# A change to a kernel

A Trainium2 kernel in Tile for eight cores. Each change is traced through the code before it is run; then its result is given, and at the end why.

## The inputs

From the reference program:

~~~python
kernel_name = 'mk_sandwich_d1_jaxref_r4_9d0476'
~~~

The reference program's inputs, by name, type and shape, before any split over the cores:

~~~text
L0_attn_x: bfloat16 [4, 1024, 256]
L0_attn_W_dq: bfloat16 [64, 256]
L0_attn_W_uq: bfloat16 [256, 64]
L0_attn_W_dkv: bfloat16 [64, 256]
L0_attn_W_uk: bfloat16 [256, 64]
L0_attn_W_uv: bfloat16 [256, 64]
L0_attn_W_o: bfloat16 [256, 256]
L0_ffn_Wg: bfloat16 [256, 8]
L0_ffn_gamma: bfloat16 [8, 256]
L0_ffn_beta: bfloat16 [8, 256]
L0_ffn_W1: bfloat16 [8, 256, 1024]
L0_ffn_b1: bfloat16 [8, 1024]
L0_ffn_W2: bfloat16 [8, 1024, 256]
L0_ffn_b2: bfloat16 [8, 256]
~~~

## The kernel

This version passes the check below. Parts that the changes do not touch are left out, as marked.

~~~python
import itertools
import numpy as np
import ml_dtypes
import concourse.bass as bass
from concourse import mybir
F32 = mybir.dt.float32
BF16 = mybir.dt.bfloat16
F16 = mybir.dt.float16
ALU = mybir.AluOpType
ACTF = mybir.ActivationFunctionType
AX = mybir.AxisListType
def input_shard_spec():
    return {"L0_attn_x": (("core_a", "core_b"), None, None)}
def kernel(tc, ins, outs):
    nc = tc.nc
    out = outs[0]
    x = ins["L0_attn_x"]
    NE, D, FF = 8, 256, 1024
    C = 112
    p_idx = np.arange(128)
    blk_np = np.repeat((p_idx[:, None] // 16 == np.arange(8)[None, :])[:, :, None], 128, axis=2)
    blk_np = blk_np.reshape(128, 1024).astype(np.float16)
    dm = np.zeros((2, 128, 64), np.float32)
    for hh in range(2):
        dm[hh] = np.where(p_idx[:, None] <= 2 * np.arange(64)[None, :] + hh, 0.0, -60000.0)
    dm_np = dm.astype(np.float16)
    tri_np = (p_idx[:, None] < p_idx[None, :]).astype(np.float32)
    pack_np = np.concatenate(
        [tri_np, np.ones((128, 128)), np.tile(np.arange(1, C + 1)[None, :], (128, 1))],
        axis=1,
    ).astype(ml_dtypes.bfloat16)
    dmq_np = np.zeros((2, 128, 1792), np.float32)
    for hh in range(2):
        dmq_np[hh] = np.where(np.arange(1792)[None, :] - 768 <= 2 * p_idx[:, None] + hh, 0.0, -1e30)
    dmq_d = nc.inline_tensor(dmq_np.astype(ml_dtypes.bfloat16), name="c_dmq")
    pack_d = nc.inline_tensor(pack_np, name="c_pack")
    blk_d = nc.inline_tensor(blk_np, name="c_blk")
    dm_d = nc.inline_tensor(dm_np, name="c_dm")
    half = nc.sync.partition_id() % 2
    half_pe = nc.tensor.partition_id() % 2
    with tc.block(schedule_with_timeline_sim=True):
        with (
            tc.sbuf_pool(name="const", bufs=1) as cp,
            tc.sbuf_pool(name="work", bufs=2) as wp,
            tc.sbuf_pool(name="prob", bufs=3) as pp,
            tc.psum_pool(name="ps_s", bufs=2) as ps_s,
            tc.psum_pool(name="ps_o", bufs=1) as ps_o,
            tc.psum_pool(name="ps_m", bufs=1) as ps_m,
            tc.psum_pool(name="ps_f", bufs=2) as ps_f,
        ):
            x_sb = cp.tile([128, 8, 256], BF16, name="x_sb")
            x_own = cp.tile([128, 4, 256], BF16, name="x_own")
            xv = x[0].rearrange("(t p) c -> p t c", p=128)
            nc.sync.dma_start(out=x_sb[:, 0:2, :], in_=xv[:, 0:2, :])
            wdq = cp.tile([64, 256], BF16, name="wdq")
            wdkv = cp.tile([64, 256], BF16, name="wdkv")
            wuq = cp.tile([128, 2, 64], BF16, name="wuq")
            wuk = cp.tile([128, 2, 64], BF16, name="wuk")
            wuv = cp.tile([128, 2, 64], BF16, name="wuv")
            wo = cp.tile([128, 2, 256], BF16, name="wo")
            ident_t = cp.tile([128, 128], BF16, name="ident")
            ident = ident_t[:]
            pack = cp.tile([128, 256 + C], BF16, name="pack")
            tri = pack[:, 0:128]
            ones = pack[:, 128:256]
            iota1 = pack[:, 256 : 256 + C]
            blk = cp.tile([128, 8, 128], F16, name="blk")
            dmask = cp.tile([128, 64], F16, name="dmask")
            xo = x[0].rearrange("(j p h) c -> h p j c", p=128, h=2)
            nc.sync.dma_start(out=wdkv[:], in_=ins["L0_attn_W_dkv"][:])
            nc.sync.dma_start(out=wdq[:], in_=ins["L0_attn_W_dq"][:])
            nc.sync.dma_start(out=wuq[:], in_=ins["L0_attn_W_uq"][:].rearrange("(a p) l -> p a l", p=128))
            nc.sync.dma_start(out=wuk[:], in_=ins["L0_attn_W_uk"][:].rearrange("(a p) l -> p a l", p=128))
            nc.sync.dma_start(out=blk[:], in_=blk_d[:].rearrange("p (i q) -> p i q", i=8))
            nc.sync.dma_start(out=x_sb[:, 2:4, :], in_=xv[:, 2:4, :])
            nc.sync.dma_start(out=dmask[:], in_=dm_d[bass.ds(half, 1), :, :].squeeze(0))
            nc.sync.dma_start(out=wuv[:], in_=ins["L0_attn_W_uv"][:].rearrange("(a p) l -> p a l", p=128))
            nc.sync.dma_start(out=wo[:], in_=ins["L0_attn_W_o"][:].rearrange("(a p) l -> p a l", p=128))
            nhalf = cp.tile([128, 8], F32, name="nhalf")
            nc.gpsimd.memset(nhalf[:], -0.5)
            warm = cp.tile([128, 1], F32, name="warm")
            nc.scalar.activation(warm[:], nhalf[:, 0:1], ACTF.Exp)
            dcol = cp.tile([128, 128], F32, name="dcol")
            nc.gpsimd.iota(
                dcol[:], pattern=[[1, 128]], base=0, channel_multiplier=-1, allow_small_or_imprecise_dtypes=True
            )
            nc.vector.tensor_scalar(ident, dcol[:], 0.0, None, ALU.is_equal)
            wg = cp.tile([128, 2, 8], BF16, name="wg")
            nc.sync.dma_start(out=wg[:], in_=ins["L0_ffn_Wg"][:].rearrange("(a p) e -> p a e", p=128))
            vecs = cp.tile([128, 128], BF16, name="vecs")
            nc.gpsimd.memset(vecs[:], 0.0)
            nc.sync.dma_start(out=vecs[0:16, :], in_=ins["L0_ffn_gamma"][:].rearrange("e (a p) -> (e a) p", p=128))
            nc.sync.dma_start(out=vecs[16:32, :], in_=ins["L0_ffn_beta"][:].rearrange("e (a p) -> (e a) p", p=128))
            nc.sync.dma_start(out=vecs[32:96, :], in_=ins["L0_ffn_b1"][:].rearrange("e (a p) -> (e a) p", p=128))
            b2 = cp.tile([8, 256], BF16, name="b2")
            nc.sync.dma_start(out=b2[:], in_=ins["L0_ffn_b2"][:])
# ... lines 97 to 99 left out
            w1 = cp.tile([128, NE, 2, FF], BF16, name="w1")
            w2 = cp.tile([128, NE, 8, D], BF16, name="w2")
# ... lines 102 to 104 left out
            ident16 = cp.tile([128, 128], F16, name="ident16")
            nc.vector.tensor_scalar(ident16[:], dcol[:], 0.0, None, ALU.is_equal)
            v_aug = cp.tile([128, 8, 16, 17], BF16, name="v_aug")
            nc.gpsimd.memset(v_aug[:, :, :, 16:17], 1.0)
            def rpow(dst, src, eps):
                n = src.shape[-1]
                t = wp.tile([128, 8], F32, name="rp_t")
                nc.vector.tensor_scalar(t[:, 0:n], src, eps, None, ALU.add)
                nc.gpsimd.tensor_tensor(dst, t[:, 0:n], nhalf[:, 0:n], ALU.pow)
            with tc.high_priority(offset=-3000):
                wz = cp.tile([128, 128], BF16, name="wz")
                nc.vector.memset(wz[:], 0.0)
                wu = ps_o.tile([128, 128], F32, name="o")
                for _ in range(100):
                    nc.tensor.matmul(wu[:], lhsT=wz[:], rhs=wz[:], start=True, stop=True)
            wT = cp.tile([128, 2, 128], BF16, name="wT")
            pw = ps_f.tile([128, 2, 128], BF16, tag="f")
            for a in range(2):
                nc.tensor.transpose(pw[:, a, 0:64], wdq[:, a * 128 : (a + 1) * 128], ident[0:64, 0:64])
                nc.tensor.transpose(pw[:, a, 64:128], wdkv[:, a * 128 : (a + 1) * 128], ident[0:64, 0:64])
            nc.scalar.copy(wT[:], pw[:])
            wuqT = cp.tile([64, 2, 128], BF16, name="wuqT")
            pu = ps_f.tile([64, 2, 128], BF16, tag="f")
            for a in range(2):
                nc.tensor.transpose(pu[:, a, :], wuq[:, a, :], ident)
            nc.scalar.copy(wuqT[:], pu[:])
            z16 = cp.tile([64, 64], F16, name="z16")
            pz = ps_m.tile([64, 64], F32, tag="m")
            for a in range(2):
                nc.tensor.matmul(pz[:], lhsT=wuq[:, a, :], rhs=wuk[:, a, :], start=(a == 0), stop=(a == 1))
            nc.scalar.copy(z16[:], pz[:])
            mk = cp.tile([64, 256], F16, name="mk")
            pm = ps_f.tile([64, 256], F32, tag="f")
            nc.tensor.matmul(pm[:], lhsT=z16[:], rhs=wdq[:], start=True, stop=True)
            nc.scalar.copy(mk[:], pm[:])
            woT = cp.tile([128, 2, 256], BF16, name="woT")
            veff = cp.tile([64, 256], F16, name="veff")
            def prep_veff():
                pwo = ps_f.tile([128, 2, 256], BF16, tag="f")
                for a in range(2):
                    for b in range(2):
                        nc.tensor.transpose(pwo[:, a, b * 128 : (b + 1) * 128], wo[:, b, a * 128 : (a + 1) * 128], ident)
                nc.scalar.copy(woT[:], pwo[:])
                pv = ps_m.tile([64, 256], F32, tag="m")
                for a in range(2):
                    nc.tensor.matmul(pv[:], lhsT=wuv[:, a, :], rhs=woT[:, a, :], start=(a == 0), stop=(a == 1))
                nc.scalar.copy(veff[:], pv[:])
            vecT = cp.tile([128, 96], F32, name="vecT")
            gbT = cp.tile([128, 2, 2, 8], F32, name="gbT")
            def prep_vecs():
                pvt = ps_f.tile([128, 128], BF16, tag="f")
                nc.tensor.transpose(pvt[:], vecs[:], ident)
                nc.vector.tensor_copy(vecT[:], pvt[:, 0:96])
                nc.gpsimd.tensor_copy(gbT[:], vecT[:, 0:32].rearrange("p (n e a) -> p n a e", n=2, a=2))
            kT = cp.tile([128, 2, 1024], F16, name="kT")
            qm_all = cp.tile([128, 4, 2, 8, 128], F16, name="qm_all")
            def prep(j):
                on_act = nc.scalar.copy
                on_dve = nc.vector.tensor_copy
                early = on_act if j < 2 else on_dve
                h = wp.tile([128, 2, 256], F16, name="h")
                mv = wp.tile([128, 2, 2], F32, name="mv")
                rs = wp.tile([128, 2], F32, name="rs")
                for u in range(2):
                    st = wp.tile([128, 6], F32, name="st")
# ... lines 170 to 172 left out
                if j == 0:
                    for u in range(2):
                        nc.vector.tensor_scalar(
                            h[:, u, :], x_sb[:, 2 * j + u, :], mv[:, u, 0:1], rs[:, u : u + 1], ALU.subtract, ALU.mult
                        )
                else:
                    nmr = wp.tile([128, 2], F32, name="nmr")
                    nc.vector.scalar_tensor_tensor(nmr[:], mv[:, :, 0], -1.0, rs[:], ALU.mult, ALU.mult)
                    for u in range(2):
                        nc.gpsimd.tensor_scalar(
                            h[:, u, :], x_sb[:, 2 * j + u, :], rs[:, u : u + 1], nmr[:, u : u + 1], ALU.mult, ALU.add
                        )
                ph = ps_f.tile([128, 2, 256], F16, tag="f")
                for u in range(2):
                    for a in range(2):
                        nc.tensor.transpose(
                            ph[:, a, u * 128 : (u + 1) * 128], h[:, u, a * 128 : (a + 1) * 128], ident16[:]
                        )
                hT = wp.tile([128, 2, 256], F16, name="hT")
                if j < 2:
                    on_dve(hT[:, 0], ph[:, 0])
                    on_act(hT[:, 1], ph[:, 1])
                else:
                    on_dve(hT[:], ph[:])
                pc = ps_f.tile([64, 256], F32, tag="f")
                for a in range(2):
                    nc.tensor.matmul(pc[:], lhsT=wT[:, a, 64:128], rhs=hT[:, a, :], start=(a == 0), stop=(a == 1))
                pa = ps_m.tile([64, 128], F32, tag="m")
                for a in range(2):
                    own = hT[:, a, :].rearrange("p (q h) -> p q h", h=2)[:, :, bass.ds(half_pe, 1)]
                    nc.tensor.matmul(
                        pa[:], lhsT=wT[:, a, 0:64], rhs=own.rearrange("p q h -> p (q h)"), start=(a == 0), stop=(a == 1)
                    )
                ca = wp.tile([64, 256], F16, name="ca")
                on_dve(ca[:], pc[:])
                aq = wp.tile([64, 128], F16, name="aq")
                early(aq[:], pa[:])
                pq = ps_f.tile([128, 2, 128], F32, tag="f")
                for g in range(2):
                    nc.tensor.matmul(pq[:, g, :], lhsT=wuqT[:, g, :], rhs=aq[:], start=True, stop=True)
                pk = ps_f.tile([128, 2, 256], F32, tag="f")
                for g in range(2):
                    nc.tensor.matmul(pk[:, g, :], lhsT=mk[:, g * 128 : (g + 1) * 128], rhs=ca[:], start=True, stop=True)
                qT = wp.tile([128, 2, 128], F16, name="qT")
                for g in range(2):
                    on_dve(qT[:, g], pq[:, g])
                early(kT[:, 0, j * 256 : (j + 1) * 256], pk[:, 0, :])
                qm = qm_all[:, j]
                for g in range(2):
                    eng = nc.gpsimd if (j > 0 and g == 1) else nc.vector
                    eng.tensor_tensor(
                        qm[:, g], qT[:, g, :].unsqueeze(1).to_broadcast([128, 8, 128]), blk[:], ALU.mult
                    )
                    if g == 0:
                        early(kT[:, 1, j * 256 : (j + 1) * 256], pk[:, 1, :])
                if j == 0:
                    prep_veff()
                pvv = ps_m.tile([128, 2, 256], F32, tag="m")
                for u in range(2):
                    nc.tensor.matmul(pvv[:, u, :], lhsT=ca[:, u * 128 : (u + 1) * 128], rhs=veff[:], start=True, stop=True)
                on_act(v_aug[:, 2 * j : 2 * j + 2, :, 0:16], pvv[:].rearrange("p u (h d) -> p u h d", d=16))
            pend = [cp.tile([128, 16, 128], BF16, name=f"pend{i}") for i in range(2)]
            def attention(j, hook=None):
                qm = qm_all[:, j]
                o = ps_o.tile([128, 16, 17], F32, name="o")
                first = [True]
                chunks = [(kb, g) for kb in range(2 * j + 1) for g in range(2)] + [(2 * j + 1, None)]
                def scores(kb, g):
                    s = ps_s.tile([128, 2, 512], F32, name="s")
                    end = g is None
                    masked = kb >= 2 * j
                    for n in range(2):
                        gg = n if end else g
                        rhs = qm[:, gg, :, 64:128] if end else qm[:, gg, 4 * n : 4 * n + 4, :]
                        nc.tensor.matmul(
                            s[:, n, :],
                            lhsT=kT[:, gg, kb * 128 : (kb + 1) * 128],
                            rhs=rhs,
                            start=True,
                            stop=not masked,
                        )
                        if masked:
                            nh = 8 if end else 4
                            dst = s[:, n, :].rearrange("p (i q) -> p i q", i=nh)[:, :, 0:64]
                            nc.tensor.matmul(
                                dst,
                                lhsT=ident16[:],
                                rhs=dmask[:].unsqueeze(1).to_broadcast([128, nh, 64]),
                                start=False,
                                stop=True,
                            )
                    if not end:
                        p = pp.tile([128, 8, 128], BF16, name="p")
                        nc.scalar.activation(
                            p[:], s[:].rearrange("p a (i q) -> p (a i) q", q=128), ACTF.Exp, scale=0.25
                        )
                    else:
                        p = pend[j % 2]
                        nc.scalar.activation(
                            p[:, :, 64:128], s[:].rearrange("p a (i q) -> p (a i) q", q=64), ACTF.Exp, scale=0.25
                        )
                    return p
                def pvmm(kb, g, p, last):
                    heads = range(16) if g is None else range(8 * g, 8 * g + 8)
                    for n, hd in enumerate(heads):
                        nc.tensor.matmul(
                            o[:, hd, :],
                            lhsT=p[:, n, :],
                            rhs=v_aug[:, kb, hd, :],
                            start=first[0],
                            stop=last,
                            skip_group_check=True,
                        )
                        first[0] = False
                prev = None
                for c in chunks:
                    p = scores(*c)
                    if prev is not None:
                        pvmm(*prev, False)
                    if hook is not None:
                        hook()
                    prev = (*c, p)
                pvmm(*prev, True)
                return o
            x1 = cp.tile([128, 4, 256], F32, name="x1")
            xf = cp.tile([128, 4, 256], F32, name="xf")
            xh = cp.tile([128, 4, 256], F16, name="xh")
            cw16 = cp.tile([128, 4, 8], F16, name="cw16")
            mask = cp.tile([128, 4, 8], BF16, name="mask")
            oh = cp.tile([128, 4, NE, C], BF16, name="oh")
            iota8 = cp.tile([128, 8], F32, name="iota8")
            nc.gpsimd.iota(iota8[:], pattern=[[1, 8]], base=0, channel_multiplier=0, allow_small_or_imprecise_dtypes=True)
            rl_all = cp.tile([128, 4, 16], F32, name="rl_all")
            pos_all = cp.tile([128, 4, 8], BF16, name="pos_all")
            ehalf = cp.tile([128, 3], F32, name="ehalf")
            nc.gpsimd.memset(ehalf[:, 0:2], -0.5)
            nc.gpsimd.memset(ehalf[:, 2:3], 0.5)
            etile = cp.tile([128, 1], F32, name="etile")
            nc.gpsimd.memset(etile[:], float(np.e))
            def at(t, j):
                return t[:, j] if isinstance(j, int) else t[:, bass.ds(j, 1)].squeeze(1)
            def post(j, o, fb=None):
                x1j, xoj = at(x1, j), at(x_own, j)
                if fb is None:
                    rl, xfj, xhj, cwj = rl_all[:, j, :], xf[:, j, :], xh[:, j, :], cw16[:, j, :]
                else:
                    rl, xfj, xhj, cwj = fb
                nc.vector.reciprocal(rl, o[:, :, 16])
                y = wp.tile([128, 16, 16], F32, name="y")
                nc.vector.tensor_tensor(y[:], o[:, :, 0:16], rl.unsqueeze(2).to_broadcast([128, 16, 16]), ALU.mult)
                yf = y[:].rearrange("p h d -> p (h d)")
                st = wp.tile([128, 6], F32, name="st2")
                mv = wp.tile([128, 2], F32, name="mv2")
                rs = wp.tile([128, 1], F32, name="rs2")
                nc.vector.bn_stats(out=st[:], in_=yf)
                nc.vector.bn_aggr(out=mv[:], in_=st[:])
                rpow(rs[:], mv[:, 1:2], 1e-5)
                nc.vector.scalar_tensor_tensor(x1j, yf, rs[:, 0:1], xoj, ALU.mult, ALU.add)
                nsh = wp.tile([128, 1], F32, name="nsh")
                nc.vector.scalar_tensor_tensor(nsh[:], mv[:, 0:1], -1.0, rs[:], ALU.mult, ALU.mult)
                st1 = wp.tile([128, 6], F32, name="st3")
                mv1 = wp.tile([128, 2], F32, name="mv3")
                nc.vector.bn_stats(out=st1[:], in_=x1j)
                nc.vector.bn_aggr(out=mv1[:], in_=st1[:])
                vv = wp.tile([128, 3], F32, name="vv")
                pw3 = wp.tile([128, 3], F32, name="pw3")
                nc.vector.tensor_scalar(
                    vv[:, 1:3], mv1[:, 1:2].to_broadcast([128, 2]), 1.0 + 1e-6, 1e-11, ALU.mult, ALU.add
                )
                nc.vector.tensor_scalar(vv[:, 0:1], mv1[:, 1:2], 1e-5, None, ALU.add)
# ... lines 343 to 345 left out
                rinv = wp.tile([128, 1], F32, name="rinv")
                nc.vector.tensor_tensor(rinv[:], r1, pw3[:, 2:3], ALU.mult)
                nmr = wp.tile([128, 1], F32, name="nmr1")
# ... lines 349 to 351 left out
                px = ps_m.tile([128, 2, 128], F16, tag="m")
                for a in range(2):
                    nc.tensor.transpose(px[:, a, :], xhj[:, a * 128 : (a + 1) * 128], ident16[:])
                xhT = wp.tile([128, 2, 128], F16, name="xhT")
                nc.vector.tensor_copy(xhT[:], px[:])
                pg = ps_m.tile([128, 8], F32, tag="m")
                for a in range(2):
                    nc.tensor.matmul(pg[:], lhsT=xhT[:, a, :], rhs=wg[:, a, :], start=(a == 0), stop=(a == 1))
                top = wp.tile([128, 8], F32, name="top")
                nc.vector.max(out=top[:], in_=pg[:])
                ix = wp.tile([128, 8], mybir.dt.uint32, name="ix")
                nc.vector.max_index(out=ix[:], in_max=top[:], in_values=pg[:])
                ixf = wp.tile([128, 2], F32, name="ixf")
                nc.vector.tensor_copy(ixf[:], ix[:, 0:2])
                m1 = wp.tile([128, 8], F32, name="m1")
# ... lines 367 to 369 left out
                else:
                    msk_t = wp.tile([128, 8], BF16, name="msk_fb")
                    msk = msk_t[:]
                nc.vector.scalar_tensor_tensor(msk, iota8[:], ixf[:, 1:2], m1[:], ALU.is_equal, ALU.add)
                def weights():
                    dlt = wp.tile([128, 1], F32, name="dlt")
                    nc.vector.tensor_scalar(dlt[:], top[:, 1:2], top[:, 0:1], rinv[:, 0:1], ALU.subtract, ALU.mult)
                    ex = wp.tile([128, 1], F32, name="ex")
                    nc.gpsimd.tensor_tensor(ex[:], etile[:], dlt[:], ALU.pow)
                    wts = wp.tile([128, 2], F32, name="wts")
                    nc.vector.tensor_scalar(wts[:, 1:2], ex[:], 1.0, None, ALU.add)
                    nc.vector.reciprocal(wts[:, 0:1], wts[:, 1:2])
                    nc.vector.tensor_tensor(wts[:, 1:2], ex[:], wts[:, 0:1], ALU.mult)
                    m2 = wp.tile([128, 8], F32, name="m2")
                    nc.vector.tensor_scalar(m2[:], iota8[:], ixf[:, 1:2], wts[:, 1:2], ALU.is_equal, ALU.mult)
                    nc.vector.scalar_tensor_tensor(cwj, m1[:], wts[:, 0:1], m2[:], ALU.mult, ALU.add)
# ... lines 386 to 388 left out
                pr = ps_m.tile([128, 8], F32, tag="m")
# ... lines 390 to 402 left out
            acc = cp.tile([128, 4, 256], F32, name="acc")
            outb = cp.tile([128, 4, 256], BF16, name="outb")
            def ffn(j0, late):
                tiles = (j0, j0 + 1)
                def evac_copy(dst, src):
                    if late:
                        nc.scalar.copy(dst, src)
                    else:
                        nc.vector.tensor_copy(dst, src)
                xn = wp.tile([128, 2, NE, C], BF16, name="xn", bufs=1)
                for hf in range(2):
                    for a in range(2):
                        px = ps_f.tile([128, 4, C], F32, tag="f")
# ... lines 416 to 429 left out
                        else:
# ... lines 431 to 434 left out
                            xg = wp.tile([128, 4, C], F32, name="xg")
# ... lines 436 to 438 left out
                oht = wp.tile([128, 2, NE, 128], BF16, name="oht", bufs=2)
                cwT = wp.tile([8, 2, 128], F16, name="cwT")
                pws = ps_f.tile([128, 8], F32, tag="f")
# ... lines 442 to 446 left out
                wsl = wp.tile([128, 8], F32, name="wsl")
                nc.vector.tensor_copy(wsl[0:C, :], pws[0:C, :])
                for n, j in enumerate(tiles):
                    pt = ps_f.tile([128, NE, 128], BF16, tag="f")
# ... lines 451 to 453 left out
                    pct = ps_f.tile([8, 128], F16, tag="f")
                    nc.tensor.transpose(pct[:], cw16[:, j, :], ident16[:])
                    evac_copy(cwT[:, n, :], pct[:])
                    yield
                eo = wp.tile([128, NE, 256], BF16, name="eo", bufs=2)
                if late:
                    late_tiles.extend((xn, wsl, cwT, eo))
                def mm1(e):
                    hT = wp.tile([128, 8, C], BF16, name="hT_ffn", bufs=3)
                    if late or e > 0:
                        pl = ps_s.tile([128, 2, 512], F32, name="s")
                        halves = [pl[:, hf, 0 : 4 * C].rearrange("p (f c) -> p f c", c=C) for hf in range(2)]
                    else:
                        halves = [None, None]
                    for hf in range(2):
                        ph = halves[hf]
                        if ph is None:
                            pht = ps_f.tile([128, 4, C], F32, tag="f")
                            ph = pht[:]
                        for i in range(4):
                            f = 4 * hf + i
                            for a in range(2):
                                nc.tensor.matmul(
                                    ph[:, i, :],
                                    lhsT=w1[:, e, a, f * 128 : (f + 1) * 128],
                                    rhs=xn[:, a, e, :],
                                    start=(a == 0),
                                    stop=(a == 1),
                                )
                        if hf == 0:
                            b1h = vecT[:, 32 + 8 * e : 36 + 8 * e].unsqueeze(2).to_broadcast([128, 4, C])
                            nc.vector.tensor_tensor(hT[:, 0:4, :], ph, b1h, ALU.add)
                            nc.vector.tensor_scalar(hT[:, 0:4, :], hT[:, 0:4, :], 0.0, None, ALU.max)
                        else:
                            for i in range(4):
                                f = 4 + i
                                b1c = vecT[:, 32 + 8 * e + f : 33 + 8 * e + f]
                                nc.scalar.activation(hT[:, f, :], ph[:, i, :], ACTF.Relu, bias=b1c)
                    return hT
                def mm2(e, hT):
                    po = ps_f.tile([128, 256], F32, tag="f")
                    for f in range(8):
                        nc.tensor.matmul(
                            po[0:C, :], lhsT=hT[:, f, :], rhs=w2[:, e, f, :], start=(f == 0), stop=(f == 7)
                        )
                    nc.scalar.activation(eo[0:C, e, :], po[0:C, :], ACTF.Copy, scale=wsl[0:C, e : e + 1])
                hT = mm1(0)
                for e in range(NE):
                    nxt = mm1(e + 1) if e + 1 < NE else None
                    yield
                    mm2(e, hT)
                    hT = nxt
                    yield
                for n, j in enumerate(tiles):
                    py = ps_f.tile([128, 256], F32, tag="f")
                    nc.tensor.matmul(py[:], lhsT=cwT[:, n, :], rhs=b2[:], start=True, stop=False)
                    for e in range(NE):
                        nc.tensor.matmul(
                            py[:], lhsT=oht[0:C, n, e, :], rhs=eo[0:C, e, :], start=False, stop=(e == NE - 1)
                        )
                    nc.vector.tensor_tensor(acc[:, j, :], py[:], xf[:, j, :], ALU.add)
                    yield
            LO, HI = 2.0**-100, 2.0**110
            flag = cp.tile([128, 1], mybir.dt.int32, name="flag")
            late_tiles = []
            def guard():
                ok = wp.tile([128, 96], BF16, name="ok", bufs=1)
                t = wp.tile([128, 64], F32, name="ok_t", bufs=1)
                rl = rl_all[:].rearrange("p j h -> p (j h)")
                nc.vector.tensor_scalar(t[:], rl, 1.0 / HI, None, ALU.is_ge)
                nc.vector.scalar_tensor_tensor(ok[:, 0:64], rl, 1.0 / LO, t[:], ALU.is_le, ALU.mult)
                nc.vector.tensor_scalar(
                    ok[:, 64:96], pos_all[:].rearrange("p j e -> p (j e)"), float(C), None, ALU.is_le
                )
                red = wp.tile([128, 1], BF16, name="ok_red", bufs=1)
                nc.vector.tensor_reduce(red[:], ok[:], AX.X, ALU.min)
                pf = ps_m.tile([128, 1], F32, tag="m")
                nc.tensor.matmul(pf[:], lhsT=ones, rhs=red[:], start=True, stop=True)
                nc.vector.tensor_scalar(flag[:], pf[:], 127.5, None, ALU.is_lt)
                return nc.values_load(flag[0:1, 0:1], min_val=0, max_val=1)
            def fallback():
                dmq = oh[:, 0:2].rearrange("p j e c -> p (j e c)")
                nc.sync.dma_start(out=dmq, in_=dmq_d[bass.ds(half, 1), :, :].squeeze(0))
                sm = x_sb[:].rearrange("p t c -> p (t c)").bitcast(F32)
                p = blk[:].rearrange("p i q -> p (i q)").bitcast(BF16)
                hTf = pend[0][:].rearrange("p (f b) c -> p f (b c)", b=2)[:, :, 0:128]
                qf = qm_all[:].rearrange("p j g i q -> p (j g i) q")
                oS = wp.tile([128, 16, 17], F32, name="oS", bufs=1)
                with tc.For_i(0, 4, 1) as j:
                    with tc.For_i(0, 8, 1) as i:
                        for g in range(2):
                            s = ps_s.tile([128, 1024], F32, name="s")
                            for c0 in (0, 512):
                                nc.tensor.matmul(
                                    s[:, c0 : c0 + 512],
                                    lhsT=qf[:, bass.ds(j * 16 + (g * 8 + i), 1), :].squeeze(1),
                                    rhs=kT[:, g, c0 : c0 + 512],
                                    start=True,
                                    stop=True,
                                )
                            nc.vector.tensor_tensor(sm, s[:], dmq[:, bass.ds(768 - j * 256, 1024)], ALU.add)
                            mx = wp.tile([128, 1], F32, name="mx_fb")
                            nc.vector.tensor_reduce(mx[:], sm, AX.X, ALU.max)
                            nmx = wp.tile([128, 1], F32, name="nmx_fb")
                            nc.vector.tensor_scalar(nmx[:], mx[:], -0.25, None, ALU.mult)
                            nc.scalar.activation(p, sm, ACTF.Exp, bias=nmx[:, 0:1], scale=0.25)
                            ppt = ps_f.tile([128, 8, 128], BF16, tag="f")
                            for b in range(8):
                                nc.tensor.transpose(ppt[:, b, :], p[:, b * 128 : (b + 1) * 128], ident)
                            pT = pp.tile([128, 8, 128], BF16, name="p")
                            nc.vector.tensor_copy(pT[:], ppt[:])
                            oh_ps = ps_m.tile([128, 17], F32, tag="m")
                            for b in range(8):
                                nc.tensor.matmul(
                                    oh_ps[:],
                                    lhsT=pT[:, b, :],
                                    rhs=v_aug[:, b, bass.ds(g * 8 + i, 1), :].squeeze(1),
                                    start=(b == 0),
                                    stop=(b == 7),
                                )
                            nc.vector.tensor_copy(oS[:, bass.ds(g * 8 + i, 1), :].squeeze(1), oh_ps[:])
                    rl = wp.tile([128, 16], F32, name="rl_fb")
                    xff = wp.tile([128, 256], F32, name="fin")
                    xhf = wp.tile([128, 256], F16, name="xh_fb")
                    cwb = wp.tile([128, 8], F16, name="cw_fb")
                    post(j, oS, (rl[:], xff[:], xhf[:], cwb[:]))
                    cwf = wp.tile([128, 8], F32, name="cwf_fb", bufs=1)
                    nc.vector.tensor_copy(cwf[:], cwb[:])
                    pct = ps_m.tile([8, 128], F16, tag="m")
                    nc.tensor.transpose(pct[:], cwb[:], ident16[:])
                    ct = wp.tile([8, 128], F16, name="ct_fb")
                    nc.vector.tensor_copy(ct[:], pct[:])
                    py = ps_f.tile([128, 256], F32, tag="f")
                    nc.tensor.matmul(py[:], lhsT=ct[:], rhs=b2[:], start=True, stop=True)
                    nc.vector.tensor_tensor(at(acc, j), py[:], xff[:], ALU.add)
                    px = ps_m.tile([128, 2, 128], F16, tag="m")
                    for a in range(2):
                        nc.tensor.transpose(px[:, a, :], xhf[:, a * 128 : (a + 1) * 128], ident16[:])
                    xhT = wp.tile([128, 2, 128], F16, name="xhT")
                    nc.vector.tensor_copy(xhT[:], px[:])
                    with tc.For_i(0, NE, 1) as e:
                        xnf = wp.tile([128, 2, 128], BF16, name="xnf")
# ... lines 596 to 601 left out
                        for f in range(8):
                            ph = ps_f.tile([128, 128], F32, tag="f")
# ... lines 604 to 614 left out
                        po = ps_f.tile([128, 256], F32, tag="f")
# ... lines 616 to 629 left out
            def final(j):
                st = wp.tile([128, 6], F32, name="st4")
                mv = wp.tile([128, 2], F32, name="mv4")
                rs = wp.tile([128, 1], F32, name="rs4")
                nc.vector.bn_stats(out=st[:], in_=acc[:, j, :])
                nc.vector.bn_aggr(out=mv[:], in_=st[:])
                rpow(rs[:], mv[:, 1:2], 1e-5)
                t = wp.tile([128, 256], F32, name="fin")
                nc.vector.tensor_scalar(t[:], acc[:, j, :], mv[:, 0:1], None, ALU.subtract)
                nc.vector.scalar_tensor_tensor(outb[:, j, :], t[:], rs[:, 0:1], x1[:, j, :], ALU.mult, ALU.add)
            every = [cp.tile([128, 8, 256], BF16, name=f"every{j}") for j in range(4)]
            def exchange(cc, j):
                cc.remote_dma_broadcast_einops(
                    every[j][:], outb[:, j, :], remote_sem=cc.sems[j], repeat="R p f -> S p R f"
                )
                cc.wait_inc(cc.sems[j], 16, acquire=[every[j][:]])
                eng = nc.sync if j % 2 == 0 else nc.scalar
                eng.dma_start(
                    out=out.rearrange("b (j p h) c -> j p b (h c)", p=128, h=2)[j],
                    in_=every[j][:].rearrange("p (b h) c -> p b (h c)", h=2),
                )
# ... lines 651 to 688 left out
~~~

## The check

Each version is built for the chip and then run in the instruction-level simulator with its race detector on. The run must end, and the outputs must be finite and agree with the reference within bounds. A version can fail by a data race, a semaphore race, a deadlock, NaN or inf, wrong values, a read of memory that it has not written, or a refusal by the build. The simulator fills memory that was never written with NaN and refuses most reads of bytes that still belong to an earlier tile. Tile gives a tile its slot at its first write; tiles of one tag take their slots in the order in which the code first writes them, while other ready work may be reordered; a deadlock over slots is found when the kernel is built. The race detector takes semaphore waits and drains, with what follows from them, as order. Queue order serves between TensorE's matmuls and transposes, except in the row-tile case below; on another engine it does not order a compute instruction's write after an earlier compute instruction's read, whatever the distance. It also counts as data races, when nothing orders them, two engines on one PSUM bank and 32-partition quadrant, reads included; two matmuls from different row tiles of one tiling mode into one bank and quadrant; and two Pool instructions in which different Q7 cores both read or both write the same 16 partitions, the cores being counted from each operand's start partition. A wait on an engine's compute instruction covers its earlier compute instructions. Most reads of SBUF or PSUM bytes last written under another tensor's name are refused, padding included.

## Change 1, to the kernel above

~~~diff
--- before.py
+++ after.py
@@ -18,8 +18,8 @@
     NE, D, FF = 8, 256, 1024
     C = 112
     p_idx = np.arange(128)
-    blk_np = np.repeat((p_idx[:, None] // 16 == np.arange(8)[None, :])[:, :, None], 128, axis=2)
-    blk_np = blk_np.reshape(128, 1024).astype(np.float16)
+    blk_np = np.repeat((p_idx[:, None] % 64 // 16 == np.arange(4)[None, :])[:, :, None], 128, axis=2)
+    blk_np = blk_np.reshape(128, 512).astype(np.float16)
     dm = np.zeros((2, 128, 64), np.float32)
     for hh in range(2):
         dm[hh] = np.where(p_idx[:, None] <= 2 * np.arange(64)[None, :] + hh, 0.0, -60000.0)
@@ -46,7 +46,7 @@
             tc.psum_pool(name="ps_s", bufs=2) as ps_s,
             tc.psum_pool(name="ps_o", bufs=1) as ps_o,
             tc.psum_pool(name="ps_m", bufs=1) as ps_m,
-            tc.psum_pool(name="ps_f", bufs=2) as ps_f,
+            tc.psum_pool(name="ps_f", bufs=1) as ps_f,
         ):
             x_sb = cp.tile([128, 8, 256], BF16, name="x_sb")
             x_own = cp.tile([128, 4, 256], BF16, name="x_own")
@@ -64,14 +64,14 @@
             tri = pack[:, 0:128]
             ones = pack[:, 128:256]
             iota1 = pack[:, 256 : 256 + C]
-            blk = cp.tile([128, 8, 128], F16, name="blk")
+            blk = cp.tile([128, 4, 128], F16, name="blk")
             dmask = cp.tile([128, 64], F16, name="dmask")
             xo = x[0].rearrange("(j p h) c -> h p j c", p=128, h=2)
             nc.sync.dma_start(out=wdkv[:], in_=ins["L0_attn_W_dkv"][:])
             nc.sync.dma_start(out=wdq[:], in_=ins["L0_attn_W_dq"][:])
             nc.sync.dma_start(out=wuq[:], in_=ins["L0_attn_W_uq"][:].rearrange("(a p) l -> p a l", p=128))
             nc.sync.dma_start(out=wuk[:], in_=ins["L0_attn_W_uk"][:].rearrange("(a p) l -> p a l", p=128))
-            nc.sync.dma_start(out=blk[:], in_=blk_d[:].rearrange("p (i q) -> p i q", i=8))
+            nc.sync.dma_start(out=blk[:], in_=blk_d[:].rearrange("p (i q) -> p i q", i=4))
             nc.sync.dma_start(out=x_sb[:, 2:4, :], in_=xv[:, 2:4, :])
             nc.sync.dma_start(out=dmask[:], in_=dm_d[bass.ds(half, 1), :, :].squeeze(0))
             nc.sync.dma_start(out=wuv[:], in_=ins["L0_attn_W_uv"][:].rearrange("(a p) l -> p a l", p=128))
@@ -124,17 +124,17 @@
                 nc.tensor.transpose(pw[:, a, 64:128], wdkv[:, a * 128 : (a + 1) * 128], ident[0:64, 0:64])
             nc.scalar.copy(wT[:], pw[:])
             wuqT = cp.tile([64, 2, 128], BF16, name="wuqT")
-            pu = ps_f.tile([64, 2, 128], BF16, tag="f")
+            pu = ps_m.tile([64, 2, 128], BF16, tag="m")
             for a in range(2):
                 nc.tensor.transpose(pu[:, a, :], wuq[:, a, :], ident)
             nc.scalar.copy(wuqT[:], pu[:])
             z16 = cp.tile([64, 64], F16, name="z16")
-            pz = ps_m.tile([64, 64], F32, tag="m")
+            pz = ps_f.tile([64, 64], F32, tag="f")
             for a in range(2):
                 nc.tensor.matmul(pz[:], lhsT=wuq[:, a, :], rhs=wuk[:, a, :], start=(a == 0), stop=(a == 1))
             nc.scalar.copy(z16[:], pz[:])
             mk = cp.tile([64, 256], F16, name="mk")
-            pm = ps_f.tile([64, 256], F32, tag="f")
+            pm = ps_m.tile([64, 256], F32, tag="m")
             nc.tensor.matmul(pm[:], lhsT=z16[:], rhs=wdq[:], start=True, stop=True)
             nc.scalar.copy(mk[:], pm[:])
             woT = cp.tile([128, 2, 256], BF16, name="woT")
@@ -157,7 +157,7 @@
                 nc.vector.tensor_copy(vecT[:], pvt[:, 0:96])
                 nc.gpsimd.tensor_copy(gbT[:], vecT[:, 0:32].rearrange("p (n e a) -> p n a e", n=2, a=2))
             kT = cp.tile([128, 2, 1024], F16, name="kT")
-            qm_all = cp.tile([128, 4, 2, 8, 128], F16, name="qm_all")
+            qm_all = cp.tile([128, 4, 2, 4, 128], F16, name="qm_all")
             def prep(j):
                 on_act = nc.scalar.copy
                 on_dve = nc.vector.tensor_copy
@@ -194,10 +194,10 @@
                     on_act(hT[:, 1], ph[:, 1])
                 else:
                     on_dve(hT[:], ph[:])
-                pc = ps_f.tile([64, 256], F32, tag="f")
+                pc = ps_m.tile([64, 256], F32, tag="m")
                 for a in range(2):
                     nc.tensor.matmul(pc[:], lhsT=wT[:, a, 64:128], rhs=hT[:, a, :], start=(a == 0), stop=(a == 1))
-                pa = ps_m.tile([64, 128], F32, tag="m")
+                pa = ps_f.tile([64, 128], F32, tag="f")
                 for a in range(2):
                     own = hT[:, a, :].rearrange("p (q h) -> p q h", h=2)[:, :, bass.ds(half_pe, 1)]
                     nc.tensor.matmul(
@@ -207,7 +207,7 @@
                 on_dve(ca[:], pc[:])
                 aq = wp.tile([64, 128], F16, name="aq")
                 early(aq[:], pa[:])
-                pq = ps_f.tile([128, 2, 128], F32, tag="f")
+                pq = ps_m.tile([128, 2, 128], F32, tag="m")
                 for g in range(2):
                     nc.tensor.matmul(pq[:, g, :], lhsT=wuqT[:, g, :], rhs=aq[:], start=True, stop=True)
                 pk = ps_f.tile([128, 2, 256], F32, tag="f")
@@ -221,7 +221,7 @@
                 for g in range(2):
                     eng = nc.gpsimd if (j > 0 and g == 1) else nc.vector
                     eng.tensor_tensor(
-                        qm[:, g], qT[:, g, :].unsqueeze(1).to_broadcast([128, 8, 128]), blk[:], ALU.mult
+                        qm[:, g], qT[:, g, :].unsqueeze(1).to_broadcast([128, 4, 128]), blk[:], ALU.mult
                     )
                     if g == 0:
                         early(kT[:, 1, j * 256 : (j + 1) * 256], pk[:, 1, :])
@@ -234,33 +234,38 @@
             pend = [cp.tile([128, 16, 128], BF16, name=f"pend{i}") for i in range(2)]
             def attention(j, hook=None):
                 qm = qm_all[:, j]
-                o = ps_o.tile([128, 16, 17], F32, name="o")
-                first = [True]
+                o = ps_o.tile([128, 2, 512], F32, name="o")
+                first = [True, True]
                 chunks = [(kb, g) for kb in range(2 * j + 1) for g in range(2)] + [(2 * j + 1, None)]
                 def scores(kb, g):
                     s = ps_s.tile([128, 2, 512], F32, name="s")
                     end = g is None
                     masked = kb >= 2 * j
-                    for n in range(2):
-                        gg = n if end else g
-                        rhs = qm[:, gg, :, 64:128] if end else qm[:, gg, 4 * n : 4 * n + 4, :]
-                        nc.tensor.matmul(
-                            s[:, n, :],
-                            lhsT=kT[:, gg, kb * 128 : (kb + 1) * 128],
-                            rhs=rhs,
-                            start=True,
-                            stop=not masked,
-                        )
-                        if masked:
-                            nh = 8 if end else 4
-                            dst = s[:, n, :].rearrange("p (i q) -> p i q", i=nh)[:, :, 0:64]
+                    rows = [slice(0, 64), slice(64, 128)]
+                    keys = slice(kb * 128, (kb + 1) * 128)
+                    for gg in range(2) if end else (g,):
+                        for r in range(2):
                             nc.tensor.matmul(
-                                dst,
-                                lhsT=ident16[:],
-                                rhs=dmask[:].unsqueeze(1).to_broadcast([128, nh, 64]),
-                                start=False,
-                                stop=True,
+                                s[:, r, gg * 256 : (gg + 1) * 256] if end else s[:, r, :],
+                                lhsT=kT[rows[r], gg, keys],
+                                rhs=qm[rows[r], gg, :, 64:128] if end else qm[rows[r], gg, :, :],
+                                start=(gg == 0 or not end),
+                                stop=not masked,
+                                skip_group_check=end,
                             )
+                    if masked:
+                        for swap in range(2):
+                            for r in range(2):
+                                b = r ^ swap
+                                nh = 8 if end else 4
+                                nc.tensor.matmul(
+                                    s[:, b, :].rearrange("p (i q) -> p i q", i=nh)[:, :, 0:64],
+                                    lhsT=ident16[rows[r], :],
+                                    rhs=dmask[rows[r], :].unsqueeze(1).to_broadcast([64, nh, 64]),
+                                    start=False,
+                                    stop=(swap == 1),
+                                    skip_group_check=end,
+                                )
                     if not end:
                         p = pp.tile([128, 8, 128], BF16, name="p")
                         nc.scalar.activation(
@@ -273,17 +278,21 @@
                         )
                     return p
                 def pvmm(kb, g, p, last):
-                    heads = range(16) if g is None else range(8 * g, 8 * g + 8)
+                    if g is None:
+                        heads = [8 * gg + 4 * r + i for r in range(2) for gg in range(2) for i in range(4)]
+                    else:
+                        heads = range(8 * g, 8 * g + 8)
                     for n, hd in enumerate(heads):
-                        nc.tensor.matmul(
-                            o[:, hd, :],
-                            lhsT=p[:, n, :],
-                            rhs=v_aug[:, kb, hd, :],
-                            start=first[0],
-                            stop=last,
-                            skip_group_check=True,
-                        )
-                        first[0] = False
+                        for r in range(2):
+                            nc.tensor.matmul(
+                                o[:, r, 17 * hd : 17 * hd + 17],
+                                lhsT=p[64 * r : 64 * r + 64, n, :],
+                                rhs=v_aug[64 * r : 64 * r + 64, kb, hd, :],
+                                start=first[r],
+                                stop=last,
+                                skip_group_check=True,
+                            )
+                            first[r] = False
                 prev = None
                 for c in chunks:
                     p = scores(*c)
@@ -317,6 +326,12 @@
                     rl, xfj, xhj, cwj = rl_all[:, j, :], xf[:, j, :], xh[:, j, :], cw16[:, j, :]
                 else:
                     rl, xfj, xhj, cwj = fb
+                if fb is None:
+                    os_t = wp.tile([128, 16, 17], F32, name="os", bufs=1)
+                    o1 = wp.tile([128, 272], F32, name="o1", bufs=1)
+                    nc.scalar.copy(o1[:], o[:, 1, 0:272])
+                    nc.vector.tensor_tensor(os_t[:].rearrange("p h d -> p (h d)"), o[:, 0, 0:272], o1[:], ALU.add)
+                    o = os_t
                 nc.vector.reciprocal(rl, o[:, :, 16])
                 y = wp.tile([128, 16, 16], F32, name="y")
                 nc.vector.tensor_tensor(y[:], o[:, :, 0:16], rl.unsqueeze(2).to_broadcast([128, 16, 16]), ALU.mult)
@@ -460,7 +475,7 @@
                     late_tiles.extend((xn, wsl, cwT, eo))
                 def mm1(e):
                     hT = wp.tile([128, 8, C], BF16, name="hT_ffn", bufs=3)
-                    if late or e > 0:
+                    if True:
                         pl = ps_s.tile([128, 2, 512], F32, name="s")
                         halves = [pl[:, hf, 0 : 4 * C].rearrange("p (f c) -> p f c", c=C) for hf in range(2)]
                     else:
@@ -505,7 +520,7 @@
                     hT = nxt
                     yield
                 for n, j in enumerate(tiles):
-                    py = ps_f.tile([128, 256], F32, tag="f")
+                    py = (ps_f if n == 0 else ps_m).tile([128, 256], F32, tag="f" if n == 0 else "m")
                     nc.tensor.matmul(py[:], lhsT=cwT[:, n, :], rhs=b2[:], start=True, stop=False)
                     for e in range(NE):
                         nc.tensor.matmul(
@@ -535,18 +550,25 @@
                 dmq = oh[:, 0:2].rearrange("p j e c -> p (j e c)")
                 nc.sync.dma_start(out=dmq, in_=dmq_d[bass.ds(half, 1), :, :].squeeze(0))
                 sm = x_sb[:].rearrange("p t c -> p (t c)").bitcast(F32)
-                p = blk[:].rearrange("p i q -> p (i q)").bitcast(BF16)
+                p = pend[1][:].rearrange("p a b -> p (a b)")[:, 0:1024]
                 hTf = pend[0][:].rearrange("p (f b) c -> p f (b c)", b=2)[:, :, 0:128]
+                qz = wp.tile([128, 2, 128], F16, name="qz", bufs=1)
+                nc.vector.memset(qz[:], 0.0)
                 qf = qm_all[:].rearrange("p j g i q -> p (j g i) q")
                 oS = wp.tile([128, 16, 17], F32, name="oS", bufs=1)
                 with tc.For_i(0, 4, 1) as j:
-                    with tc.For_i(0, 8, 1) as i:
-                        for g in range(2):
+                    with tc.For_i(0, 4, 1) as i:
+                        for g, r in ((0, 0), (0, 1), (1, 0), (1, 1)):
+                            rows = slice(64 * r, 64 * r + 64)
+                            hd = i + (8 * g + 4 * r)
+                            nc.vector.tensor_copy(
+                                qz[rows, r, :], qf[rows, bass.ds(j * 8 + (g * 4 + i), 1), :].squeeze(1)
+                            )
                             s = ps_s.tile([128, 1024], F32, name="s")
                             for c0 in (0, 512):
                                 nc.tensor.matmul(
                                     s[:, c0 : c0 + 512],
-                                    lhsT=qf[:, bass.ds(j * 16 + (g * 8 + i), 1), :].squeeze(1),
+                                    lhsT=qz[:, r, :],
                                     rhs=kT[:, g, c0 : c0 + 512],
                                     start=True,
                                     stop=True,
@@ -567,11 +589,11 @@
                                 nc.tensor.matmul(
                                     oh_ps[:],
                                     lhsT=pT[:, b, :],
-                                    rhs=v_aug[:, b, bass.ds(g * 8 + i, 1), :].squeeze(1),
+                                    rhs=v_aug[:, b, bass.ds(hd, 1), :].squeeze(1),
                                     start=(b == 0),
                                     stop=(b == 7),
                                 )
-                            nc.vector.tensor_copy(oS[:, bass.ds(g * 8 + i, 1), :].squeeze(1), oh_ps[:])
+                            nc.vector.tensor_copy(oS[:, bass.ds(hd, 1), :].squeeze(1), oh_ps[:])
                     rl = wp.tile([128, 16], F32, name="rl_fb")
                     xff = wp.tile([128, 256], F32, name="fin")
                     xhf = wp.tile([128, 256], F16, name="xh_fb")
~~~

### Trace

1. Hunks in order.
   - `blk_np`: `p % 64 // 16` against 4 columns, shape [128, 512].
   - `ps_f`: `bufs=1`.
   - `blk` becomes [128, 4, 128] with its DMA at `i=4`.
   - Set-up and `prep`: `pu`, `pm`, `pc`, `pq` move to tag "m"; `pz`, `pa` move to "f".
   - `qm_all` becomes [128, 4, 2, 4, 128], with the broadcast at 4.
   - `attention`: `o` becomes [128, 2, 512] (two banks); score, mask and value matmuls are split over partitions 0-63 and 64-127.
   - `post`: `o1` and `os_t` sum the two banks.
   - `ffn`: `mm1` always uses tag "s"; the second `py` uses "m".
   - `fallback`: `p` lives in `pend[1]`; new `qz`; loop over (g, r).

2. PSUM space. `ps_s` is 2 slots of 2 banks = 4, `ps_o` 1 of 2 = 2, `ps_m` 1, `ps_f` 1. The total is 8 of 8 banks. `wu` of tag "o" takes the same two-bank slot. It fits exactly. SBUF shrinks: `blk` loses 1 KiB and `qm_all` 8 KiB per partition, against about 2.6 KiB for `os`, `o1` and `qz`.

3. Does one slot for "f" and one for "m" close a cycle at build? Set-up: `pw` (f) is read into `wT`, `pu` (m) into `wuqT`, `pz` (f) into `z16`, then `pm` (m) into `mk`. Each last read stands before the next first write of its tag. `prep`: `ph` (f) is read by the `hT` copies before `pa` (f); `pc` (m) is read by `on_dve(ca[:], pc[:])` before `pq` (m); `aq` reads `pa` before `pk` (f). `qT` reads `pq`, and both `kT` copies read `pk`, before `prep_veff` writes `pwo` (f) and `pv` (m). `pvv` (m) follows the `veff` copy. In `ffn`, `py` for n=0 (f) and n=1 (m) are each read by the `acc` add. No printed read of a tile follows its successor's write. Parts of `ffn` are left out; the printed lines show no cycle.

4. Head arithmetic. With `p % 64 // 16`, row 70 gives 6 // 16 = 0, so rows 64-79 serve column 0 of the upper half, which is head 4. In bank r, slot i is head 8g + 4r + i, and `p` slot n = 4r + i matches `range(8 * g, 8 * g + 8)`. In the end chunk, columns are gg*256 + i*64, so n = 8r + 4gg + i, and the list yields 8gg + 4r + i in the same nesting. These agree.

5. Accumulation bits in `o`. `first[r]` gives each bank one `start=True`; 17*16 = 272 columns fit within 512. Later heads find clear bits and overwrite, which is the first idiom of the Trainium skill's PSUM page. The end scores work likewise: gg=0 starts, and gg=1 writes columns 256-511 with clear bits.

6. Do the value matmuls mix row tiles in a bank? Head hd, r=0 reads partitions 0-63 and writes `o[:, 0, ...]`; r=1 reads 64-127 and writes `o[:, 1, ...]`. Each row tile keeps its own bank throughout. The same holds for scores: `s[:, r, :]` with `rows[r]`. Both close on the index r.

7. Do the mask matmuls keep that rule? The lines are `for swap in range(2): for r in range(2): b = r ^ swap`, writing `s[:, b, :]` from `ident16[rows[r], :]` and `dmask[rows[r], :]`. The first chunk for j=0 is (0, 0), and `masked = kb >= 2 * j` is 0 >= 0, true. TensorE's order by hand:
   - score r=0, rows 0-63, bank 0 of `s`;
   - score r=1, rows 64-127, bank 1;
   - swap=0, r=0: rows 0-63, bank 0;
   - swap=0, r=1: rows 64-127, bank 1;
   - swap=1, r=0, b=1: rows 0-63, bank 1;
   - swap=1, r=1, b=0: rows 64-127, bank 0.

   The fourth and fifth are neighbours, come from different 64-row tiles, and both write bank 1 over all 128 output partitions, hence all four quadrants. The sixth meets the first and third in bank 0 the same way.

8. Does anything order the fourth before the fifth? Both are TensorE instructions on one `s` tile. No other engine's instruction stands between them; the Exp that reads `s` comes after all six. Tile gives two TensorE instructions queue order only, and that does not serve across row tiles. The Trainium skill's PSUM page says different row tiles may not access one bank at the same time, that software must synchronise them, and that such pairs raise the collision error or give silently wrong sums. Its TensorE page puts the starts of matmuls in distinct row groups about 4 ns apart, so a 256-column stream certainly overlaps its neighbour. FIFO completion does not separate the writes while both stream. The suspicion stands.

9. How often? Every j masks chunks kb = 2j (g=0 and g=1) and 2j+1, so it recurs; a middle trip, j=2, hits it at kb=4 and kb=5. In the end chunk nh=8, and the pattern is the same. The sums themselves would be complete: each bank receives mask rows 0-63 and 64-127 once each, so the values are intended to be right. The fault is purely the unordered pair.

10. `post`: ScalarE reads bank 1 into `o1`, and VectorE reads bank 0 with one PSUM input plus SBUF `o1`. The banks differ, and `o1` is written before its read. Columns 0-271 are all written by the sixteen heads. Closed.

11. `fallback`: `qz` is zeroed, then rows r of column r are overwritten, so the other half stays zero and K=128 is a full-array matmul. `p` is 1024 columns of `pend[1]`, apart from `hTf` in `pend[0]`. Part of the function is left out; nothing printed fails.

12. Weighing. The build shows no cycle, excess space or illegal operand in the printed lines. The first certain fault is the swapped mask pair in the first attention chunk: two row tiles writing one PSUM bank and quadrant with no semaphore between. It does not depend on the schedule, since queue order on TensorE is all there is. The forecast is a data race reported as a PSUM bank conflict.

Verdict before the run: it fails with a data race (chance of passing: 6 in 100).

### Result

The version failed with a data race.

~~~text
concourse.bass_interp.WorkerRaceCondition: Worker process crashed during simulation: 1 (exit code 1), 2 (exit code 1), 3 (exit code 1), 4 (exit code 1), 5 (exit code 1), 6 (exit code 1), 7 (exit code 1), 8 (exit code 1)
Worker 1 raised bass_rust.PsumBankConflict: PSUM bank conflict (core 0): PE WRITE(s_450) and the earlier PE WRITE(s_450) both use PSUM bank 1, partitions 0-31, and nothing orders them: the earlier instruction is PE instruction #208 and engine PE is only synchronized with PE instructions through #164. PSUM collision: two Tensor Engine matmuls from different row tiles (stationary operands at SBUF partitions 64 and 0, tiling mode 64x128) write the same PSUM bank quadrant (partitions 0-127 and 0-127) without ordering. The PE array runs different row tiles of one tiling mode concurrently; on trn2 t [cut]
Prior Instruction I-454 :  PE Matmult out=[dt.float32@s_450_set+512:[[1024, 128], [128, 4], [1, 64]]] in=[dt.float16@dmask_132_set+4096:[[64, 64], [0, 4], [1, 64]], dt.float16@ident16_179_set+8192:[[128, 64], [1, 128]]] start_tensor_calc=False stop_tensor_calc=False tile_size=(64, 128) tile_position=(64, 0) ldweights=False  layer=timed_kernel
Current Instruction I-455 :  PE Matmult out=[dt.float32@s_450_set+512:[[1024, 128], [128, 4], [1, 64]]] in=[dt.float16@dmask_132_set:[[64, 64], [0, 4], [1, 64]], dt.float16@ident16_179_set:[[128, 64], [1, 128]]] start_tensor_calc=False stop_tensor_calc=True tile_size=(64, 128) tile_position=(0, 0) ldweights=False  layer=timed_kernel
Prior Instruction Traceback:
File "kernel.py", line 677, in kernel
o = attention(0)
File "kernel.py", line 298, in attention
p = scores(*c)
File "kernel.py", line 261, in scores
nc.tensor.matmul(
~~~

## Why change 1 failed

Another version passed the same check. Against the failing version:

~~~diff
--- before.py
+++ after.py
@@ -20,9 +20,9 @@
     p_idx = np.arange(128)
     blk_np = np.repeat((p_idx[:, None] % 64 // 16 == np.arange(4)[None, :])[:, :, None], 128, axis=2)
     blk_np = blk_np.reshape(128, 512).astype(np.float16)
-    dm = np.zeros((2, 128, 64), np.float32)
+    dm = np.zeros((2, 128, 128), np.float32)
     for hh in range(2):
-        dm[hh] = np.where(p_idx[:, None] <= 2 * np.arange(64)[None, :] + hh, 0.0, -60000.0)
+        dm[hh] = np.where(p_idx[None, :] <= 2 * (p_idx[:, None] % 64) + hh, 0.0, -60000.0)
     dm_np = dm.astype(np.float16)
     tri_np = (p_idx[:, None] < p_idx[None, :]).astype(np.float32)
     pack_np = np.concatenate(
@@ -65,7 +65,7 @@
             ones = pack[:, 128:256]
             iota1 = pack[:, 256 : 256 + C]
             blk = cp.tile([128, 4, 128], F16, name="blk")
-            dmask = cp.tile([128, 64], F16, name="dmask")
+            dmask = cp.tile([128, 128], F16, name="dmask")
             xo = x[0].rearrange("(j p h) c -> h p j c", p=128, h=2)
             nc.sync.dma_start(out=wdkv[:], in_=ins["L0_attn_W_dkv"][:])
             nc.sync.dma_start(out=wdq[:], in_=ins["L0_attn_W_dq"][:])
@@ -254,18 +254,16 @@
                                 skip_group_check=end,
                             )
                     if masked:
-                        for swap in range(2):
-                            for r in range(2):
-                                b = r ^ swap
-                                nh = 8 if end else 4
-                                nc.tensor.matmul(
-                                    s[:, b, :].rearrange("p (i q) -> p i q", i=nh)[:, :, 0:64],
-                                    lhsT=ident16[rows[r], :],
-                                    rhs=dmask[rows[r], :].unsqueeze(1).to_broadcast([64, nh, 64]),
-                                    start=False,
-                                    stop=(swap == 1),
-                                    skip_group_check=end,
-                                )
+                        for r in range(2):
+                            nh = 8 if end else 4
+                            nc.tensor.matmul(
+                                s[:, r, :].rearrange("p (i q) -> p i q", i=nh)[:, :, 0:64],
+                                lhsT=dmask[rows[r], :],
+                                rhs=ident16[rows[r], rows[r]].unsqueeze(1).to_broadcast([64, nh, 64]),
+                                start=False,
+                                stop=True,
+                                skip_group_check=end,
+                            )
                     if not end:
                         p = pp.tile([128, 8, 128], BF16, name="p")
                         nc.scalar.activation(
~~~

The message names two mask matmuls of `attention(0)`, I-454 and I-455. Both write `s_450` from element 512, which is bank 1.

The cause is `b = r ^ swap` with `lhsT=ident16[rows[r], :]`. I-454 is swap=0, r=1, b=1: stationary rows 64-127, `tile_position=(64, 0)`, no stop. I-455 is swap=1, r=0, b=1: rows 0-63, `tile_position=(0, 0)`, stop set. `nh` is 4, so each streams 4 × 64 = 256 columns over all 128 output partitions.

The deciding rule is in the message and on the Trainium skill's PSUM page: row tiles of one tiling mode run concurrently and must not write one bank and quadrant unordered. Queue order does not serve there. The message confirms that no wait lies between: PE is synchronized only through #164, and I-454 is #208.

The original kernel used `lhsT=ident16[:]`, all 128 rows, so it had no row tiles there.

The repair is a cure. Each bank gets one mask matmul, from the row tile that wrote its scores: `s[:, r, :]` with `dmask[rows[r], :]` stationary and `ident16[rows[r], rows[r]]` moving. The transposed 128-column `dm` lets 64 contraction rows yield the whole mask: output (key, q) equals `dm` at row 64r + q, the same condition as before.

A chip would be harmed: the PSUM page measured error 1004 for such pairs at four or more fp32 columns. The repaired version on a chip: not run.

The trace in hindsight. The forecast was right. Step 7 decided it: its "fourth and fifth are neighbours" are I-454 and I-455, with the bank, rows and output partitions that the message prints. Step 8 supplied the rule. The bank total of 8, the 2,688 added bytes, the head order and the masked chunks all recount. Steps 3 and 11 rested partly on left-out lines of `ffn` and `fallback`, and say so. That simulation began settles that the build accepted the slots and operands of steps 2 and 3. The passing version leaves the head order, the two-bank `o` and the `post` sum of steps 4, 5 and 10 as they were, and its values agreed.

To carry over. When a matmul is split over row halves of the array, list for every matmul, mask accumulations included, its stationary start partition and output bank. Two row tiles of one mode may share a bank and quadrant only with a synchronisation between them, since queue order is not enough.
